# A change to a kernel

A Trainium2 kernel in raw Bass. Each change is traced through the code before it is run; then its result is given, and at the end why.

## The inputs

From the reference program:

~~~python
kernel_name = 'mk_xattn_ffn_d1_seqx_r2_7ed6f2'
~~~

The reference program's inputs, by name, type and shape:

~~~text
x: float32 [16, 224, 512]
ctx_1024: float32 [16, 750, 512]
L0_xattn_Wq: float32 [512, 512]
L0_xattn_Wk: float32 [512, 512]
L0_xattn_Wv: float32 [512, 512]
L0_xattn_Wo: float32 [512, 512]
L0_ffn_W_sw: float32 [512, 8]
L0_ffn_b_sw: float32 [8]
L0_ffn_W1: float32 [8, 512, 2048]
L0_ffn_b1: float32 [8, 2048]
L0_ffn_W2: float32 [8, 2048, 512]
L0_ffn_b2: float32 [8, 512]
~~~

## The kernel

This version passes the check below. Parts that the changes do not touch are left out, as marked.

~~~python
from contextlib import ExitStack
import concourse.bass as bass
from concourse import mybir
ALU = mybir.AluOpType
ACT = mybir.ActivationFunctionType
AX_X = mybir.AxisListType.X
F32 = mybir.dt.float32
F32R = mybir.dt.float32r
BF16 = mybir.dt.bfloat16
I32 = mybir.dt.int32
U32 = mybir.dt.uint32
P = 128
EPS = 1e-5
STRETCH = 2.0 ** 0.5 / 1.41421
NOWHERE = 65536.0
C_ID, C_LOW, C_ONE, C_BASE, C_RANK, C_TOK, C_END = 0, 128, 240, 352, 368, 384, 386
def wait_alone(eng, sem, count, settled):
    if not isinstance(count, int):
        count = eng.compute_val(count)
        eng.wait_ge(settled, 1)
    eng.wait_ge(sem, count)
def later(eng, sem, count):
    if not (isinstance(count, int) and count <= 0):
        eng.wait_ge(sem, count)
MID_LINKS = 37
class Links:
    def __init__(self, eng, sem):
        self.eng, self.sem, self.base, self.n = eng, sem, 0, 0
# ... lines 29 to 31 left out
    def count(self):
        return self.base + self.n
    def done(self):
        self.eng.wait_ge(self.sem, self.count())
class Shapes:
    def __init__(self, x, ctx_t, w1, w2):
        self.B, self.L, self.D = x.shape
        self.S = ctx_t.shape[3]
# ... lines 40 to 45 left out
        self.TP = 112
        self.NT = self.L // self.TP
        self.KC = self.D // P
        self.SP = 125
        self.NS = self.S // self.SP
        self.G = self.H // 4
        self.HALF = self.S // 2
        self.ROW = 2 * self.D + 4
def attention_phase(nc, sh, x, ctx_t, wk_t, wv_t, wq_t, wo_t, w_sw, b_sw, consts, slots, out):
    B, L, D, S, KC, G, NS, TP, NT = sh.B, sh.L, sh.D, sh.S, sh.KC, sh.G, sh.NS, sh.TP, sh.NT
    SP, HALF, HD, ROW, E, CAP, T = sh.SP, sh.HALF, sh.HD, sh.ROW, sh.E, sh.CAP, sh.T
    NI = G * NS
    SCALE = float(HD) ** -0.5
    KQ = 12 * 16
    with ExitStack() as ctx:
        def sb(name, shape, dt=F32):
            return ctx.enter_context(nc.sbuf_tensor(name, shape, dt))
        def sem(name):
            return ctx.enter_context(nc.semaphore(name))
        ps_s = ctx.enter_context(nc.psum_tensor("ps_scores", [P, 2, 2, 512], F32))
        ps_o = ctx.enter_context(nc.psum_tensor("ps_o", [P, 512], F32))
        ps_a = ctx.enter_context(nc.psum_tensor("ps_a", [P, 512], F32))
        ps_b = ctx.enter_context(nc.psum_tensor("ps_b", [P, 512], F32))
        ps_c = ctx.enter_context(nc.psum_tensor("ps_c", [P, 512], F32))
        w_hl = {n: sb(f"w{n}_hl", [P, 2, KC, D], F32R) for n in "kvqo"}
# ... lines 71 to 77 left out
        raw = sb("ctx_raw", [P, 2, S])
        ctx_hl = sb("ctx_hl", [P, 2, KC, S], F32R)
        v_sb = sb("v_sb", [P, NS, D])
        kq_hl = sb("kq_hl", [P, 2, 2, 4 * L], F32R)
        k_st = sb("k_st", [P, 2, 4, S], F32R)
        q_st = sb("q_st", [P, 4, G, L], F32R)
# ... lines 84 to 92 stand in the diff
        mv1 = sb("mv1", [TP, NT, 2])
        mv2 = sb("mv2", [TP, NT, 2])
        var1 = sb("var1", [TP, NT])
        var2 = sb("var2", [TP, NT])
        rstd1 = sb("rstd1", [TP, NT])
# ... lines 98 to 107 left out
        posb = sb("posb", [TP, NT, E])
        eoff = sb("eoff", [TP, NT, E])
        cum = sb("cum", [TP, E])
        red = sb("red", [TP, 12, NT])
        slot_i = sb("slot_i", [TP, NT], I32)
# ... lines 113 to 119 stand in the diff
        qst_in = sem("qst_in")
        sent = sem("sent")
        k_proj, v_proj, q_proj = sem("k_proj"), sem("v_proj"), sem("q_proj")
        xn_turned, wo_out, x2_turned = sem("xn_turned"), sem("wo_out"), sem("x2_turned")
        logits_out, pos_out = sem("logits_out"), sem("pos_out")
        scores_out, pv_out = sem("scores_out"), sem("pv_out")
        w_hi, w_lo = sem("w_hi"), sem("w_lo")
        ctx_hi, ctx_lo = sem("ctx_hi"), sem("ctx_lo")
        k_hi, k_lo, q_hi, q_lo = sem("k_hi"), sem("k_lo"), sem("q_hi"), sem("q_lo")
        xnt_hi, xnt_lo, o_hi, o_lo = sem("xnt_hi"), sem("xnt_lo"), sem("o_hi"), sem("o_lo")
        x2t_hi, x2t_lo = sem("x2t_hi"), sem("x2t_lo")
        v_ready, probs_ready = sem("v_ready"), sem("probs_ready")
        router_sig = sem("router_sig")
        prep, mhalf_set = sem("prep"), sem("mhalf_set")
        cleared = sem("cleared")
        var1_ready, var2_ready = sem("var1_ready"), sem("var2_ready")
        rstd1_ready, rstd2_ready = sem("rstd1_ready"), sem("rstd2_ready")
        xn_ready, x2_ready, xn2_ready = sem("xn_ready"), sem("x2_ready"), sem("xn2_ready")
        z_ready, hot_ready, rows_ready = sem("z_ready"), sem("hot_ready"), sem("rows_ready")
        dve_link, pool_link = sem("dve_link"), sem("pool_link")
# ... lines 140 to 152 stand in the diff
            if not (isinstance(count, int) and count <= 0):
                hold(eng, s, count)
        def x_rows(b):
            return x[b].rearrange("(i p) d -> p i d", p=TP)
        block = ctx.enter_context(nc.Block())
# ... lines 158 to 210 stand in the diff
            body(B - 1, last=True)
        @block.gpsimd
        def _(pool):
            link = Links(pool, pool_link)
# ... lines 215 to 224 stand in the diff
                hold(pool, pool_link, link.count())
                nc.gpsimd.tensor_tensor(rstd[:], var[:], mhalf[:], ALU.pow).then_inc(done, 1)
            def scatter(r):
                hold(pool, rows_ready, r + 1)
                for i in range(NT):
                    nc.gpsimd.indirect_dma_start(
                        out=slots, out_offset=bass.IndirectOffsetOnAxis(ap=slot_i[:, i:i + 1].bitcast(U32), axis=0),
                        in_=rows[:, i, :], in_offset=None, bounds_check=T - 1, oob_is_err=False).then_inc(sent, 16)
                for i in range(NT):
                    nc.gpsimd.indirect_dma_start(
                        out=out, out_offset=bass.IndirectOffsetOnAxis(ap=drop_i[:, i:i + 1].bitcast(U32), axis=0),
                        in_=xn2[:, i, :], in_offset=None, bounds_check=T - 1, oob_is_err=False).then_inc(sent, 16)
# ... lines 237 to 239 left out
            hold(pool, cleared, 2)
            n = T // TP // 4
            for q in range(4):
                dst = slots[q * n * TP:(q + 1) * n * TP, :].rearrange("(i p) c -> p i c", p=TP)
                pool.dma_start(dst, rows[:, 0:1, :].broadcast_to([TP, n, ROW])).then_inc(sent, 16)
            def body(b, first=False, last=False):
# ... lines 246 to 253 stand in the diff
            assert link.n == 2
            with pool.Fori(1, B - 1) as b:
                link.base, link.n = 2 * b, 0
                body(b)
            link.base, link.n = 2 * (B - 1), 0
            body(B - 1, last=True)
            inverse_std(var2_ready, rstd2_ready, mv2, var2, rstd2, B - 1)
            scatter(B - 1)
            hold(pool, sent, 64 * (B + 1))
        @block.scalar
# ... lines 264 to 292 stand in the diff
                nc.scalar.activation(probs[0:SP, i % 3].rearrange("p (a h) l -> p a (h l)", a=2),
                                     ps_s[0:SP, i % 2, :, 0:2 * L], ACT.Sigmoid).then_inc(probs_ready, 1)
            def attended(b, g):
                act.wait_ge(pv_out, NI * b + NS * (g + 1))
                nc.scalar.copy(o_hl[:, 0, g, :], ps_o[:, 0:L]).then_inc(o_hi, 1)
            def router(r):
# ... lines 299 to 317 stand in the diff
                    if i in (2, 5, 8, 11):
# ... lines 319 to 334 stand in the diff
            v = nc.vector
            link = Links(dve, dve_link)
            def less(dst, whole, hi, scale=None):
                if scale is None:
# ... lines 339 to 352 stand in the diff
                for i in range(NT):
                    link(v.bn_stats(st[:, i, :], src(i)))
                hold(dve, dve_link, link.count())
                for i in range(NT):
                    ins = v.bn_aggr(mv[:, i, :], st[:, i, :])
                    if i < NT - 1:
# ... lines 359 to 366 stand in the diff
                                    ALU.subtract, ALU.mult).then_inc(xn_ready, 1)
# ... lines 368 to 375 stand in the diff
                less(tok_hl[:, 1, :, cols], source[:, 0:KC * TP].rearrange("p (c t) -> p c t", t=TP),
                     tok_hl[:, 0, :, cols]).then_inc(done, 1)
# ... lines 378 to 393 stand in the diff
            def norm2(r):
                dve.wait_ge(rstd2_ready, r + 1)
                for i in range(NT):
                    v.tensor_scalar(xn2[:, i, :], rows[:, i, D:2 * D], mv2[:, i, 0:1], rstd2[:, i:i + 1],
                                    ALU.subtract, ALU.mult).then_inc(xn2_ready, 1)
# ... lines 399 to 404 left out
            def choose(r, bank):
# ... lines 406 to 420 left out
                v.tensor_tensor(hot16[:], cand[:], wide(best), ALU.is_equal).then_inc(hot_ready, 1)
                link(v.tensor_tensor(hot[:], cand[:], wide(best), ALU.is_equal))
            def scale_tokens(r):
# ... lines 424 to 442 left out
            def place_tokens(r, bank):
# ... lines 444 to 461 left out
                link(v.tensor_copy(rows[:, :, 2 * D].bitcast(I32), token))
                link(v.tensor_scalar(token, token, float(L), None, ALU.add))
                link(v.tensor_tensor(xn2[:, 0, :], rows[:, 0, 0:D], rows[:, 0, D:2 * D], ALU.add))
                link.done()
                v.tensor_tensor(xn2[:, 1, :], rows[:, 1, 0:D], rows[:, 1, D:2 * D], ALU.add).then_inc(rows_ready, 1)
# ... lines 467 to 477 stand in the diff
            v.tensor_copy(sw_hl[:, :, 0:E], sw_raw[:]).then_inc(prep, 1)
            dve.wait_ge(prep, 4)
            less(sw_hl[:, :, E:2 * E], sw_raw[:], sw_hl[:, :, 0:E]).then_inc(prep, 1)
            v.tensor_copy(low16[:], cst[0:TP, C_LOW:C_LOW + TP]).then_inc(prep, 1)
            v.tensor_copy(one16[:], cst[0:TP, C_ONE:C_ONE + TP]).then_inc(prep, 1)
            def body(b, first=False, last=False):
                k_split(b, 0, 0)
                k_split(b, 0, 1)
# ... lines 486 to 524 stand in the diff
                link.base, link.n = start + MID_LINKS * (b - 1), 0
                body(b)
# ... lines 527 to 541 stand in the diff
            def project_k(b, g, h, part=None):
                bank = k_bank(g, h)
                chunks = range(KC) if part is None else ((0,), (1, 2), (3,))[part]
                for k in chunks:
                    if g == 0 and h == 0:
                        pe.wait_ge(ctx_lo, 4 * b + k + 1)
                    for n, (a, c) in enumerate(three):
                        last = mm(bank[:, 0:HALF + 1], w_hl["k"][:, a, k, g * P:(g + 1) * P],
                                  ctx_hl[:, c, k, h * (HALF - 1):h * (HALF - 1) + HALF + 1],
                                  start=(k == 0 and n == 0), stop=(k == KC - 1 and n == 2))
                if part in (None, 2):
                    last.then_inc(k_proj, 1)
            def project_v(b, t):
                for k in range(KC):
                    for n, (a, c) in enumerate(three):
# ... lines 557 to 569 stand in the diff
                        last = mm(bank[0:TP, :], o_hl[:, a, g, i * TP:(i + 1) * TP], w_hl["o"][:, c, g, :],
                                  start=(g == 0 and n == 0), stop=(g == G - 1 and n == 2))
                last.then_inc(wo_out, 1)
            def turn(src, i, bank, done):
                for k in range(KC):
                    last = nc.tensor.transpose(bank[:, k * TP:(k + 1) * TP], src[:, i, k * P:(k + 1) * P], ident)
                last.then_inc(done, 1)
            def scores(b, i):
                g, t = divmod(i, NS)
                if t == 0:
                    pe.wait_ge(kst_in[g % 2], KQ * (2 * b + g // 2 + 1))
                if i == 0:
                    pe.wait_ge(qst_in, KQ * (b + 1))
# ... lines 583 to 588 left out
            def attend(b, i):
                g, t = divmod(i, NS)
                if i == 0:
                    pe.wait_ge(v_ready, NS * (b + 1))
# ... lines 593 to 600 left out
            def route(r, bank):
                pe.wait_ge(x2t_lo, 2 * r + 2)
                for i in range(NT):
                    for k in range(KC):
                        for a in (0, 1):
                            last = mm(bank[0:TP, i * P:(i + 1) * P], tok_hl[:, a, k, i * TP:(i + 1) * TP],
                                      sw_hl[:, k, :], start=(k == 0 and a == 0), stop=(k == KC - 1 and a == 1))
                last.then_inc(logits_out, 1)
            def count(r, bank):
                pe.wait_ge(hot_ready, r + 1)
                mm(bank[0:TP, 0:E], low16[:], hot16[:, 0, :], start=True, stop=True)
                mm(bank[0:TP, E:2 * E], low16[:], hot16[:, 1, :], start=True, stop=False)
# ... lines 613 to 689 stand in the diff
                attend(b, NI - 1)
# ... lines 691 to 708 stand in the diff
    NF = FC // P
    FT = CH * NF
    with ExitStack() as ctx:
        def sb(name, shape, dt=F32):
            return ctx.enter_context(nc.sbuf_tensor(name, shape, dt))
        def sem(name):
            return ctx.enter_context(nc.semaphore(name))
# ... lines 716 to 733 left out
        cst_in = sem("cst_in2")
# ... lines 735 to 745 left out
        def hold(eng, s, count):
            wait_alone(eng, s, count, b1_scaled)
# ... lines 748 to 754 left out
        def _(sp):
# ... lines 756 to 761 left out
            def load_slots(e):
                after(sp, xs_turned, KC * e)
                sp.dma_start(xs_in[:], slot_rows(e)[:, :, 0:D]).then_inc(xs_in_s, 16)
            def load_residual(e):
                after(sp, res_ready, 2 * e)
                sp.dma_start(res[:], slot_rows(e)[:, :, D:ROW]).then_inc(res_in, 16)
                sp.dma_start(b2_sb[:, 0, :], b2[e].partition_broadcast(TP)).then_inc(b2_in, 16)
            load_slots(0)
            sp.dma_start(idt[:], consts[0:TP, C_ID:C_ID + TP]).then_inc(cst_in, 16)
            sp.dma_start(b1_sb[:], b1).then_inc(cst_in, 16)
# ... lines 772 to 774 left out
            def body(e, last=False):
                for c in range(4, CH):
                    load_chunk(e, c)
                    if c == 5 and not last:
                        load_slots(e + 1)
                if not last:
                    for c in range(4):
                        load_chunk(e + 1, c)
                    load_residual(e + 1)
# ... lines 784 to 787 left out
        def _(pool):
# ... lines 789 to 799 left out
            def body(e, first=False):
                split_w2(e, 0)
                split_w2(e, 1)
                if not first:
                    store(e - 1)
                hold(pool, res_in, 16 * (e + 1))
                hold(pool, b2_in, 16 * (e + 1))
                if not first:
                    hold(pool, stored, 16 * NST * e)
                nc.gpsimd.tensor_copy(tok[:], res[:, :, D].bitcast(I32)).then_inc(res_ready, 1)
                nc.gpsimd.tensor_tensor(res_b[:], res[:, :, 0:D], b2_sb[:, 0:1, :].broadcast_to([TP, NST, D]),
                                        ALU.add).then_inc(res_ready, 1)
                for c in range(2, CH):
                    split_w2(e, c)
# ... lines 814 to 819 left out
        def _(act):
            act.wait_ge(cst_in, 32)
            nc.scalar.activation(b1s[:], b1_sb[:], ACT.Copy, scale=STRETCH).then_inc(b1_scaled, 1)
            act.wait_ge(b1_scaled, 1)
            def split_w1(e, c):
# ... lines 825 to 827 left out
                nc.scalar.copy(w1_hl[:, c % 2, 0], w1_raw[:, c % 4]).then_inc(w1_hi, 1)
            def split_slots(e):
                for k in range(KC):
                    act.wait_ge(xs_turned, KC * e + k + 1)
                    nc.scalar.copy(xs_hl[:, 0, k, :], ps_h[:, k, 0:CAP]).then_inc(xs_hi, 1)
# ... lines 833 to 839 left out
            def body(e, last=False):
                for c in range(CH):
                    if not (last and c == CH - 1):
                        split_w1(e + (c + 1) // CH, (c + 1) % CH)
                    for f in (NF * c, NF * c + 1):
                        gelu(e, f)
                    if c == CH - 1 and not last:
                        split_slots(e + 1)
# ... lines 848 to 854 left out
        def _(dve):
            v = nc.vector
            def less(dst, whole, hi):
                return v.tensor_tensor(dst, whole, hi.bitcast(F32), ALU.subtract)
            def split_w1(e, c):
                dve.wait_ge(w1_hi, CH * e + c + 1)
                less(w1_hl[:, c % 2, 1], w1_raw[:, c % 4], w1_hl[:, c % 2, 0]).then_inc(w1_lo, 1)
            def split_w2(e, c):
                dve.wait_ge(w2_hi, CH * e + c + 1)
                less(w2_hl[:, c % 2, 1], w2_raw[:, c % 4], w2_hl[:, c % 2, 0]).then_inc(w2_lo, 1)
            def split_slots(e):
                for k in range(KC):
                    dve.wait_ge(xs_hi, KC * e + k + 1)
                    less(xs_hl[:, 1, k, :], ps_h[:, k, 0:CAP], xs_hl[:, 0, k, :]).then_inc(xs_lo, 1)
# ... lines 869 to 881 left out
            def body(e, first=False, last=False):
                for c in range(CH):
                    if not (last and c == CH - 1):
                        split_w1(e + (c + 1) // CH, (c + 1) % CH)
                    split_w2(e, c)
                    for f in (NF * c, NF * c + 1):
                        split_hidden(e, f)
                    if c == 0 and not first:
                        results(e - 1)
                    if c == CH - 1 and not last:
                        split_slots(e + 1)
# ... lines 893 to 900 left out
        def _(pe):
            mm = nc.tensor.matmul
# ... lines 903 to 937 left out
            def body(e, last=False):
                for c in range(CH - 2):
                    hidden(e, c + 1)
                    outputs(e, c)
                hidden(e, CH - 1)
                outputs(e, CH - 2, (0,))
                if not last:
                    turn_slots(e + 1)
                outputs(e, CH - 2, (1,))
                if not last:
                    hidden(e + 1, 0)
                outputs(e, CH - 1)
# ... lines 950 to 974 left out
def kernel(x, ctx_1024, L0_xattn_Wq, L0_xattn_Wk, L0_xattn_Wv, L0_xattn_Wo, L0_ffn_W_sw, L0_ffn_b_sw,
# ... lines 976 to 979 left out
    B, L, D = x.shape
    S = ctx_1024.shape[1]
    E, _, F = L0_ffn_W1.shape
    KC, CH = D // P, F // 256
# ... lines 984 to 1005 left out
~~~

## The check

Each version is built for the chip and then run in the instruction-level simulator with its race detector on. The run must end, and the outputs must be finite and agree with the reference within bounds. A version can fail by a data race, a semaphore race, a deadlock, NaN or inf, wrong values, a read of memory that it has not written, or a refusal by the build. The simulator fills memory that was never written with NaN and refuses most reads of bytes that still belong to an earlier tile. The race detector takes semaphore waits and drains, with what follows from them, as order. Queue order serves between TensorE's matmuls and transposes, except in the row-tile case below; on another engine it does not order a compute instruction's write after an earlier compute instruction's read, whatever the distance. It also counts as data races, when nothing orders them, two engines on one PSUM bank and 32-partition quadrant, reads included; two matmuls from different row tiles of one tiling mode into one bank and quadrant; and two Pool instructions in which different Q7 cores both read or both write the same 16 partitions, the cores being counted from each operand's start partition. A wait on an engine's compute instruction covers its earlier compute instructions. Most reads of SBUF or PSUM bytes last written under another tensor's name are refused, padding included.

## Change 1, to the kernel above

~~~diff
--- before.py
+++ after.py
@@ -84,9 +84,12 @@
         probs = sb("probs", [P, 3, 4, L])
         tok_hl = sb("tok_hl", [P, 2, KC, L], F32R)
         o_hl = sb("o_hl", [P, 2, G, L], F32R)
-        x_in = sb("x_in", [TP, NT, D])
-        x_res = sb("x_res", [TP, NT, D])
-        rows = sb("rows", [TP, NT, ROW])
+        x_in_all = sb("x_in", [P, NT, D])
+        x_in = x_in_all[0:TP]
+        x_res_all = sb("x_res", [P, NT, D])
+        x_res = x_res_all[0:TP]
+        rows_all = sb("rows", [P, NT, ROW])
+        rows = rows_all[0:TP]
         xn2 = sb("xn2", [TP, NT, D])
         st1 = sb("st1", [TP, NT, 6])
         st2 = sb("st2", [TP, NT, 6])
@@ -113,7 +116,7 @@
         drop_i = sb("drop_i", [TP, NT], I32)
         cst_in = sem("cst_in")
         w_in = [sem(f"w_in{i}") for i in range(4)]
-        raw_in = [sem("raw_in0"), sem("raw_in1")]
+        raw_in = [sem(f"raw_in{k}") for k in range(4)]
         x_in_s = sem("x_in_s")
         xres_in = sem("xres_in")
         kst_in = [sem("kst_in0"), sem("kst_in1")]
@@ -140,13 +143,23 @@
         ident = cst[0:TP, C_ID:C_ID + TP]
         three = ((0, 0), (0, 1), (1, 0))
         w_order = (("k", wk_t), ("v", wv_t), ("q", wq_t), ("o", wo_t))
-        w_tmp = (v_sb[:, 0:4, :], probs[:, :, :, :].rearrange("p a h l -> p (a h l)")[:, 0:KC * D].rearrange("p (c d) -> p c d", d=D))
+        def as_weights(t, dims):
+            return t.rearrange(f"p {dims} -> p ({dims})")[:, 0:KC * D].rearrange("p (c d) -> p c d", d=D)
+        w_tmp = (v_sb[:, 0:4, :], as_weights(probs[:], "a b c"), as_weights(rows_all[:], "a b"),
+                 as_weights(probs[:], "a b c"))
+        K_BUF, Q_BUF = (0, 0, 1, 0), 1
+        def ctx_raw(k):
+            return raw[:, k, :] if k < 2 else (x_in_all, x_res_all)[k - 2][:].rearrange("p i d -> p (i d)")[:, 0:S]
         def k_bank(g, h):
-            return ((ps_a, ps_b), (ps_b, ps_c), (ps_b, ps_c), (ps_a, ps_b))[g][h]
+            return ((ps_a, ps_b), (ps_b, ps_c), (ps_b, ps_a), (ps_c, ps_a))[g][h]
         def v_bank(t):
-            return (ps_c, ps_a, ps_b, ps_b, ps_c, ps_a)[t]
-        def q_bank(i):
-            return (ps_c, ps_a)[i]
+            return (ps_b, ps_c, ps_a, ps_a, ps_b, ps_c)[t]
+        def turn_bank(b, i):
+            return ((ps_a, ps_b) if isinstance(b, int) and b == 0 else (ps_b, ps_c))[i]
+        def q_bank(b, i):
+            return ((ps_c, ps_a) if isinstance(b, int) and b == 0 else (ps_a, ps_b))[i]
+        x2_bank = (ps_a, ps_c)
+        o_bank = (ps_c, ps_a)
         def hold(eng, s, count):
             wait_alone(eng, s, count, mhalf_set)
         def after(eng, s, count):
@@ -158,53 +171,57 @@
         @block.sync
         def _(sp):
             sp.dma_start(w_tmp[0], wk_t).then_inc(w_in[0], 16)
-            sp.dma_start(raw[:, 0, :], ctx_t[0, 0]).then_inc(raw_in[0], 16)
-            sp.dma_start(raw[:, 1, :], ctx_t[0, 1]).then_inc(raw_in[1], 16)
-            sp.dma_start(x_in[:], x_rows(0)).then_inc(x_in_s, 16)
+            for k in range(KC):
+                sp.dma_start(ctx_raw(k), ctx_t[0, k]).then_inc(raw_in[k], 16)
+            sp.dma_start(w_tmp[1], wv_t).then_inc(w_in[1], 16)
+            sp.dma_start(x_in, x_rows(0)).then_inc(x_in_s, 16)
+            sp.dma_start(w_tmp[2], wq_t).then_inc(w_in[2], 16)
             sp.dma_start(cst[:], consts).then_inc(cst_in, 16)
-            sp.dma_start(w_tmp[1], wv_t).then_inc(w_in[1], 16)
             sp.dma_start(sw_raw[:], w_sw).then_inc(cst_in, 16)
             sp.dma_start(bsw[:], b_sw.partition_broadcast(TP)[:, None, :].broadcast_to([TP, NT, E])).then_inc(cst_in, 16)
-            for k in (2, 3):
-                hold(sp, ctx_lo, k - 1)
-                sp.dma_start(raw[:, k % 2, :], ctx_t[0, k]).then_inc(raw_in[k % 2], 16)
-            for n in (2, 3):
-                hold(sp, w_lo, n - 1)
-                sp.dma_start(w_tmp[n % 2], w_order[n][1]).then_inc(w_in[n], 16)
+            hold(sp, w_lo, 2)
+            sp.dma_start(w_tmp[3], wo_t).then_inc(w_in[3], 16)
             def stack_k(b, g):
                 hold(sp, k_lo, 8 * b + 2 * g + 2)
                 after(sp, scores_out, NI * b + NS * (g - 1))
                 for j in range(4):
                     for s, part in enumerate((0, 0, 1)):
                         sp.dma_start(k_st[32 * s:32 * s + 32, g % 2, j, :].bitcast(F32),
-                                     kq_hl[32 * j:32 * j + 32, g % 2, part, 0:S].bitcast(F32)).then_inc(kst_in[g % 2], 16)
+                                     kq_hl[32 * j:32 * j + 32, K_BUF[g], part, 0:S].bitcast(F32)).then_inc(kst_in[g % 2], 16)
             def stack_q(b):
                 hold(sp, q_lo, 2 * b + 2)
                 after(sp, scores_out, NI * b)
                 for j in range(4):
                     for s, part in enumerate((0, 1, 0)):
                         sp.dma_start(q_st[32 * s:32 * s + 32, j, :, :].rearrange("p g l -> p (g l)").bitcast(F32),
-                                     kq_hl[32 * j:32 * j + 32, 0, part, :].bitcast(F32)).then_inc(qst_in, 16)
+                                     kq_hl[32 * j:32 * j + 32, Q_BUF, part, :].bitcast(F32)).then_inc(qst_in, 16)
             def body(b, last=False, first=False):
+                if not first:
+                    stack_q(b)
+                stack_k(b, 0)
                 if not last:
                     for k in (0, 1):
-                        hold(sp, ctx_lo, 4 * b + k + 3)
-                        sp.dma_start(raw[:, k, :], ctx_t[b + 1, k]).then_inc(raw_in[k], 16)
-                stack_k(b, 0)
+                        hold(sp, ctx_lo, 4 * b + k + 1)
+                        sp.dma_start(ctx_raw(k), ctx_t[b + 1, k]).then_inc(raw_in[k], 16)
+                    hold(sp, ctx_lo, 4 * b + 3)
+                    hold(sp, xn_turned, 2 * b + 2)
+                    sp.dma_start(x_in, x_rows(b + 1)).then_inc(x_in_s, 16)
+                if first:
+                    stack_q(b)
+                else:
+                    hold(sp, x2_ready, 2 * b)
+                if not last:
+                    hold(sp, ctx_lo, 4 * b + 4)
+                    sp.dma_start(ctx_raw(3), ctx_t[b + 1, 3]).then_inc(raw_in[3], 16)
                 stack_k(b, 1)
+                stack_k(b, 2)
                 if not last:
-                    hold(sp, xn_turned, 2 * b + 2)
-                    sp.dma_start(x_in[:], x_rows(b + 1)).then_inc(x_in_s, 16)
-                stack_q(b)
-                stack_k(b, 2)
+                    hold(sp, xn_turned, 2 * b + 4)
+                    sp.dma_start(ctx_raw(2), ctx_t[b + 1, 2]).then_inc(raw_in[2], 16)
                 stack_k(b, 3)
                 if not last:
-                    for k in (2, 3):
-                        hold(sp, ctx_lo, 4 * b + k + 3)
-                        sp.dma_start(raw[:, k - 2, :], ctx_t[b + 1, k]).then_inc(raw_in[k - 2], 16)
-                if not first:
-                    hold(sp, x2_ready, 2 * b)
-                sp.dma_start(x_res[:], x_rows(b)).then_inc(xres_in, 16)
+                    hold(sp, ctx_lo, 4 * b + 8)
+                sp.dma_start(x_res, x_rows(b)).then_inc(xres_in, 16)
             body(0, first=True)
             with sp.Fori(1, B - 1) as b:
                 body(b)
@@ -215,10 +232,10 @@
             nc.gpsimd.memset(mhalf[:], -0.5).then_inc(mhalf_set, 1)
             def split_hi(b):
                 for k in range(KC):
-                    hold(pool, raw_in[k % 2], 16 * (2 * b + k // 2 + 1))
+                    hold(pool, raw_in[k], 16 * (b + 1))
                     if k == 0:
                         after(pool, k_proj, 8 * b)
-                    nc.gpsimd.tensor_copy(ctx_hl[:, 0, k, :], raw[:, k % 2, :]).then_inc(ctx_hi, 1)
+                    nc.gpsimd.tensor_copy(ctx_hl[:, 0, k, :], ctx_raw(k)).then_inc(ctx_hi, 1)
             def inverse_std(ready, done, mv, var, rstd, n):
                 hold(pool, ready, n + 1)
                 link(nc.gpsimd.tensor_scalar(var[:], mv[:, :, 1], EPS, None, ALU.add))
@@ -246,8 +263,8 @@
                 if not first:
                     inverse_std(var2_ready, rstd2_ready, mv2, var2, rstd2, b - 1)
                 if not last:
+                    inverse_std(var1_ready, rstd1_ready, mv1, var1, rstd1, b + 1)
                     split_hi(b + 1)
-                    inverse_std(var1_ready, rstd1_ready, mv1, var1, rstd1, b + 1)
                 if not first:
                     scatter(b - 1)
             body(0, first=True)
@@ -264,29 +281,32 @@
         def _(act):
             for n, (name, _) in enumerate(w_order):
                 act.wait_ge(w_in[n], 16)
-                nc.scalar.copy(w_hl[name][:, 0], w_tmp[n % 2]).then_inc(w_hi, 1)
+                nc.scalar.copy(w_hl[name][:, 0], w_tmp[n]).then_inc(w_hi, 1)
             def k_split(b, g, h):
                 if h == 0:
-                    later(act, kst_in[g % 2], KQ * (2 * b + g // 2))
-                    if g == 2:
+                    if g == 0:
+                        later(act, kst_in[1], KQ * 2 * b)
+                    elif g == 1:
+                        act.wait_ge(kst_in[0], KQ * (2 * b + 1))
+                    elif g == 2:
                         act.wait_ge(qst_in, KQ * (b + 1))
+                    else:
+                        act.wait_ge(kst_in[1], KQ * (2 * b + 1))
                 act.wait_ge(k_proj, 8 * b + 2 * g + h + 1)
                 bank = k_bank(g, h)
-                nc.scalar.copy(kq_hl[:, g % 2, 0, h * HALF:(h + 1) * HALF], bank[:, h:h + HALF]).then_inc(k_hi, 1)
+                nc.scalar.copy(kq_hl[:, K_BUF[g], 0, h * HALF:(h + 1) * HALF], bank[:, h:h + HALF]).then_inc(k_hi, 1)
             def turned(b, i, source, done, sem_in):
                 act.wait_ge(sem_in, 2 * b + i + 1)
                 dst = tok_hl[:, 0, :, i * TP:(i + 1) * TP]
                 nc.scalar.copy(dst, source[:, 0:KC * TP].rearrange("p (c t) -> p c t", t=TP)).then_inc(done, 1)
             def values(b, t):
                 act.wait_ge(v_proj, NS * b + t + 1)
-                if isinstance(b, int) and b == 0 and t < 4:
-                    act.wait_ge(w_lo, 3)
                 nc.scalar.copy(v_sb[0:SP, t, :], v_bank(t)[0:SP, :]).then_inc(v_ready, 1)
             def queries(b, i):
                 act.wait_ge(q_proj, 2 * b + i + 1)
-                if i == 0:
-                    act.wait_ge(kst_in[0], KQ * (2 * b + 1))
-                nc.scalar.activation(kq_hl[:, 0, 0, 2 * L * i:2 * L * (i + 1)], q_bank(i)[:, 0:2 * L],
+                if i == 0 and not (isinstance(b, int) and b == 0):
+                    act.wait_ge(kst_in[0], KQ * 2 * b)
+                nc.scalar.activation(kq_hl[:, Q_BUF, 0, 2 * L * i:2 * L * (i + 1)], q_bank(b, i)[:, 0:2 * L],
                                      ACT.Copy, scale=SCALE).then_inc(q_hi, 1)
             def sigmoid(b, i):
                 act.wait_ge(scores_out, NI * b + i + 1)
@@ -299,19 +319,20 @@
                 act.wait_ge(z_ready, r + 1)
                 nc.scalar.activation(sgp[:], zed[:], ACT.Sigmoid).then_inc(router_sig, 1)
                 nc.scalar.activation(sgn[:], zed[:], ACT.Sigmoid, scale=-1.0).then_inc(router_sig, 1)
-            def body(b, first=False):
-                for g in (0, 1):
-                    k_split(b, g, 0)
-                    k_split(b, g, 1)
-                turned(b, 0, ps_a, xnt_hi, xn_turned)
-                turned(b, 1, ps_b, xnt_hi, xn_turned)
+            def body(b, first=False, last=False):
+                k_split(b, 0, 0)
+                k_split(b, 0, 1)
                 for t in (0, 1, 2):
                     values(b, t)
-                queries(b, 0)
-                queries(b, 1)
+                k_split(b, 1, 0)
+                k_split(b, 1, 1)
                 for t in (3, 4, 5):
                     values(b, t)
                 if first:
+                    for i in range(NT):
+                        turned(0, i, turn_bank(0, i), xnt_hi, xn_turned)
+                    for i in range(2):
+                        queries(0, i)
                     act.wait_ge(w_lo, 4)
                 for i in range(NI):
                     sigmoid(b, i)
@@ -319,16 +340,21 @@
                         k_split(b, 2 + i // 6, (i // 3) % 2)
                     if i in (7, 13, 19):
                         attended(b, i // 6 - 1)
-                    if not first and i in (14, 16):
-                        turned(b - 1, i // 16, (ps_c, ps_a)[i // 16], x2t_hi, x2_turned)
-                    if not first and i == 20:
+                    if not first and i in (0, 1):
+                        turned(b - 1, i, x2_bank[i], x2t_hi, x2_turned)
+                    if not first and i == 9:
                         router(b - 1)
+                    if not last and i in (12, 13):
+                        turned(b + 1, i - 12, turn_bank(b + 1, i - 12), xnt_hi, xn_turned)
+                    if not last and i in (15, 17):
+                        queries(b + 1, i // 17)
                 attended(b, G - 1)
             body(0, first=True)
-            with act.Fori(1, B) as b:
+            with act.Fori(1, B - 1) as b:
                 body(b)
-            turned(B - 1, 0, ps_b, x2t_hi, x2_turned)
-            turned(B - 1, 1, ps_c, x2t_hi, x2_turned)
+            body(B - 1, last=True)
+            turned(B - 1, 0, ps_c, x2t_hi, x2_turned)
+            turned(B - 1, 1, ps_b, x2t_hi, x2_turned)
             router(B - 1)
         @block.vector
         def _(dve):
@@ -339,14 +365,11 @@
                     return v.tensor_tensor(dst, whole, hi.bitcast(F32), ALU.subtract)
                 return v.scalar_tensor_tensor(out=dst, in0=whole, scalar=scale, in1=hi.bitcast(F32),
                                               op0=ALU.mult, op1=ALU.subtract)
-            v.memset(rows[:, 0, 0:2 * D], 0.0).then_inc(cleared, 1)
-            v.memset(rows[:, 0, 2 * D:ROW].bitcast(I32), int(NOWHERE)).then_inc(cleared, 1)
             v.memset(cum[:], 0.0).then_inc(prep, 1)
-            v.memset(rows[:, 1, 2 * D:ROW].bitcast(I32), 0).then_inc(prep, 1)
-            def split_lo(b):
-                for k in range(KC):
+            def split_lo(b, chunks=range(KC)):
+                for k in chunks:
                     dve.wait_ge(ctx_hi, 4 * b + k + 1)
-                    less(ctx_hl[:, 1, k, :], raw[:, k % 2, :], ctx_hl[:, 0, k, :]).then_inc(ctx_lo, 1)
+                    less(ctx_hl[:, 1, k, :], ctx_raw(k), ctx_hl[:, 0, k, :]).then_inc(ctx_lo, 1)
             def norm_stats(src, st, mv, ready, waits=()):
                 for s, c in waits:
                     later(dve, s, c)
@@ -359,8 +382,9 @@
                         link(ins)
                     else:
                         ins.then_inc(ready, 1)
+            def norm1_stats(b):
+                norm_stats(lambda i: x_in[:, i, :], st1, mv1, var1_ready, ((x_in_s, 16 * (b + 1)),))
             def norm1(b):
-                norm_stats(lambda i: x_in[:, i, :], st1, mv1, var1_ready, ((x_in_s, 16 * (b + 1)),))
                 dve.wait_ge(rstd1_ready, b + 1)
                 for i in range(NT):
                     v.tensor_scalar(x_in[:, i, :], x_in[:, i, :], mv1[:, i, 0:1], rstd1[:, i:i + 1],
@@ -368,8 +392,8 @@
             def k_split(b, g, h):
                 dve.wait_ge(k_hi, 8 * b + 2 * g + h + 1)
                 cols = slice(h * HALF, (h + 1) * HALF)
-                less(kq_hl[:, g % 2, 1, cols], k_bank(g, h)[:, h:h + HALF],
-                     kq_hl[:, g % 2, 0, cols]).then_inc(k_lo, 1)
+                less(kq_hl[:, K_BUF[g], 1, cols], k_bank(g, h)[:, h:h + HALF],
+                     kq_hl[:, K_BUF[g], 0, cols]).then_inc(k_lo, 1)
             def turned(b, i, source, ready, done):
                 dve.wait_ge(ready, 2 * b + i + 1)
                 cols = slice(i * TP, (i + 1) * TP)
@@ -378,16 +402,16 @@
             def queries(b, i):
                 dve.wait_ge(q_hi, 2 * b + i + 1)
                 cols = slice(2 * L * i, 2 * L * (i + 1))
-                less(kq_hl[:, 0, 1, cols], q_bank(i)[:, 0:2 * L], kq_hl[:, 0, 0, cols], SCALE).then_inc(q_lo, 1)
+                less(kq_hl[:, Q_BUF, 1, cols], q_bank(b, i)[:, 0:2 * L], kq_hl[:, Q_BUF, 0, cols], SCALE).then_inc(q_lo, 1)
             def attended(b, g):
                 dve.wait_ge(o_hi, G * b + g + 1)
                 less(o_hl[:, 1, g, :], ps_o[:, 0:L], o_hl[:, 0, g, :]).then_inc(o_lo, 1)
-            def residual(r, i):
+            def residual(r, i, banks=o_bank):
                 if i == 0:
                     dve.wait_ge(sent, 64 * (r + 1))
                     dve.wait_ge(xres_in, 16 * (r + 1))
                 dve.wait_ge(wo_out, 2 * r + i + 1)
-                v.tensor_tensor(rows[:, i, D:2 * D], (ps_c, ps_a)[i][0:TP, 0:D], x_res[:, i, :],
+                v.tensor_tensor(rows[:, i, D:2 * D], banks[i][0:TP, 0:D], x_res[:, i, :],
                                 ALU.add).then_inc(x2_ready, 1)
             def norm2_stats(r):
                 norm_stats(lambda i: rows[:, i, D:2 * D], st2, mv2, var2_ready, ((x2_ready, 2 * r + 2),))
@@ -467,11 +491,17 @@
             split_lo(0)
             dve.wait_ge(w_hi, 1)
             less(w_hl["k"][:, 1], w_tmp[0], w_hl["k"][:, 0]).then_inc(w_lo, 1)
+            norm1_stats(0)
             norm1(0)
             for n in (1, 2, 3):
                 name = w_order[n][0]
                 dve.wait_ge(w_hi, n + 1)
-                less(w_hl[name][:, 1], w_tmp[n % 2], w_hl[name][:, 0]).then_inc(w_lo, 1)
+                less(w_hl[name][:, 1], w_tmp[n], w_hl[name][:, 0]).then_inc(w_lo, 1)
+                if name == "q":
+                    dve.wait_ge(w_lo, 3)
+                    v.memset(rows[:, 0, 0:2 * D], 0.0).then_inc(cleared, 1)
+                    v.memset(rows[:, 0, 2 * D:ROW].bitcast(I32), int(NOWHERE)).then_inc(cleared, 1)
+                    v.memset(rows[:, 1, 2 * D:ROW].bitcast(I32), 0).then_inc(prep, 1)
             dve.wait_ge(cst_in, 48)
             v.memset(sw_hl[:].bitcast(I32), 0).then_inc(prep, 1)
             dve.wait_ge(prep, 3)
@@ -486,39 +516,47 @@
                 if not first:
                     residual(b - 1, 0)
                     residual(b - 1, 1)
+                    norm2_stats(b - 1)
+                    if not last:
+                        norm1_stats(b + 1)
+                    norm2(b - 1)
+                    if not last:
+                        norm1(b + 1)
                 k_split(b, 1, 0)
                 k_split(b, 1, 1)
-                turned(b, 0, ps_a, xnt_hi, xnt_lo)
-                turned(b, 1, ps_b, xnt_hi, xnt_lo)
-                if not first:
-                    norm2_stats(b - 1)
-                queries(b, 0)
-                queries(b, 1)
-                if not first:
-                    norm2(b - 1)
+                if first:
+                    for i in range(NT):
+                        turned(0, i, turn_bank(0, i), xnt_hi, xnt_lo)
+                    for i in range(2):
+                        queries(0, i)
+                    norm1_stats(1)
+                    norm1(1)
+                else:
+                    turned(b - 1, 0, x2_bank[0], x2t_hi, x2t_lo)
                 k_split(b, 2, 0)
+                if not first:
+                    turned(b - 1, 1, x2_bank[1], x2t_hi, x2t_lo)
                 k_split(b, 2, 1)
                 attended(b, 0)
+                if not first:
+                    choose(b - 1, ps_b)
                 k_split(b, 3, 0)
+                if not first:
+                    scale_tokens(b - 1)
                 k_split(b, 3, 1)
+                if not last:
+                    turned(b + 1, 0, turn_bank(b + 1, 0), xnt_hi, xnt_lo)
                 attended(b, 1)
-                if not first:
-                    turned(b - 1, 0, ps_c, x2t_hi, x2t_lo)
-                    turned(b - 1, 1, ps_a, x2t_hi, x2t_lo)
                 if not last:
-                    split_lo(b + 1)
-                if not first:
-                    choose(b - 1, ps_b)
+                    turned(b + 1, 1, turn_bank(b + 1, 1), xnt_hi, xnt_lo)
+                    split_lo(b + 1, (0, 1))
+                    queries(b + 1, 0)
+                    split_lo(b + 1, (2, 3))
+                    queries(b + 1, 1)
                 attended(b, 2)
-                if not first:
-                    scale_tokens(b - 1)
-                if not last:
-                    norm1(b + 1)
                 if not first:
                     place_tokens(b - 1, ps_c)
                 attended(b, 3)
-            links = []
-            links.append(link.n)
             body(0, first=True)
             start = link.n
             with dve.Fori(1, B - 1) as b:
@@ -527,15 +565,15 @@
                 assert link.n == MID_LINKS, link.n
             link.base, link.n = start + MID_LINKS * (B - 2), 0
             body(B - 1, last=True)
-            residual(B - 1, 0)
-            residual(B - 1, 1)
+            residual(B - 1, 0, (ps_b, ps_a))
+            residual(B - 1, 1, (ps_b, ps_a))
             norm2_stats(B - 1)
             norm2(B - 1)
-            turned(B - 1, 0, ps_b, x2t_hi, x2t_lo)
-            turned(B - 1, 1, ps_c, x2t_hi, x2t_lo)
+            turned(B - 1, 0, ps_c, x2t_hi, x2t_lo)
+            turned(B - 1, 1, ps_b, x2t_hi, x2t_lo)
             choose(B - 1, ps_a)
             scale_tokens(B - 1)
-            place_tokens(B - 1, ps_b)
+            place_tokens(B - 1, ps_c)
         @block.tensor
         def _(pe):
             mm = nc.tensor.matmul
@@ -557,13 +595,15 @@
                         last = mm(v_bank(t)[0:SP, :], ctx_hl[:, a, k, t * SP:(t + 1) * SP], w_hl["v"][:, c, k, :],
                                   start=(k == 0 and n == 0), stop=(k == KC - 1 and n == 2))
                 last.then_inc(v_proj, 1)
-            def project_q(b, i):
-                for g in (2 * i, 2 * i + 1):
+            def project_q(b, i, parts=(0, 1)):
+                for part in parts:
+                    g = 2 * i + part
                     for k in range(KC):
                         for n, (a, c) in enumerate(three):
-                            last = mm(q_bank(i)[:, (g % 2) * L:(g % 2 + 1) * L], w_hl["q"][:, a, k, g * P:(g + 1) * P],
+                            last = mm(q_bank(b, i)[:, part * L:(part + 1) * L], w_hl["q"][:, a, k, g * P:(g + 1) * P],
                                       tok_hl[:, c, k, :], start=(k == 0 and n == 0), stop=(k == KC - 1 and n == 2))
-                last.then_inc(q_proj, 1)
+                if 1 in parts:
+                    last.then_inc(q_proj, 1)
             def project_o(r, i, bank):
                 for g in range(G):
                     for n, (a, c) in enumerate(three):
@@ -613,77 +653,95 @@
                 mm(bank[0:TP, E:2 * E], one16[:], hot16[:, 0, :], start=False, stop=True)
                 mm(bank[0:TP, 2 * E:3 * E], one16[:], hot16[:, 0, :], start=True, stop=False)
                 mm(bank[0:TP, 2 * E:3 * E], one16[:], hot16[:, 1, :], start=False, stop=True).then_inc(pos_out, 1)
-            def body(b, first=False):
+            def body(b, first=False, last=False):
                 if first:
                     pe.wait_ge(w_lo, 1)
+                else:
+                    pe.wait_ge(q_lo, 2 * b + 1)
                 project_k(b, 0, 0)
+                if not first:
+                    pe.wait_ge(q_lo, 2 * b + 2)
                 project_k(b, 0, 1)
                 if not first:
                     pe.wait_ge(o_lo, G * b)
-                    project_o(b - 1, 0, ps_c)
+                    project_o(b - 1, 0, o_bank[0])
                     pe.wait_ge(k_lo, 8 * b + 1)
-                    project_o(b - 1, 1, ps_a)
+                    project_o(b - 1, 1, o_bank[1])
+                else:
+                    pe.wait_ge(w_lo, 2)
                 pe.wait_ge(k_lo, 8 * b + 2)
+                project_v(b, 0)
+                if not first:
+                    pe.wait_ge(x2_ready, 2 * b - 1)
+                project_v(b, 1)
+                if not first:
+                    pe.wait_ge(x2_ready, 2 * b)
+                project_v(b, 2)
+                pe.wait_ge(v_ready, NS * b + 1)
                 project_k(b, 1, 0)
-                if not first:
-                    pe.wait_ge(x2_ready, 2 * b - 1)
+                pe.wait_ge(v_ready, NS * b + 2)
                 project_k(b, 1, 1)
-                if first:
-                    pe.wait_ge(k_lo, 1)
-                    pe.wait_ge(cst_in, 48)
-                else:
-                    pe.wait_ge(x2_ready, 2 * b)
-                pe.wait_ge(xn_ready, 2 * b + 1)
-                turn(x_in, 0, ps_a, xn_turned)
-                pe.wait_ge(k_lo, 8 * b + 3)
-                pe.wait_ge(xn_ready, 2 * b + 2)
-                turn(x_in, 1, ps_b, xn_turned)
-                if first:
-                    pe.wait_ge(w_lo, 2)
-                pe.wait_ge(k_lo, 8 * b + 4)
-                project_v(b, 0)
-                pe.wait_ge(xnt_lo, 2 * b + 1)
-                project_v(b, 1)
-                pe.wait_ge(xnt_lo, 2 * b + 2)
-                project_v(b, 2)
-                if first:
-                    pe.wait_ge(w_lo, 3)
-                pe.wait_ge(v_ready, NS * b + 1)
-                project_q(b, 0)
-                pe.wait_ge(v_ready, NS * b + 2)
-                project_q(b, 1)
                 pe.wait_ge(v_ready, NS * b + 3)
                 project_v(b, 3)
-                pe.wait_ge(q_lo, 2 * b + 1)
+                pe.wait_ge(k_lo, 8 * b + 3)
                 project_v(b, 4)
-                pe.wait_ge(q_lo, 2 * b + 2)
+                pe.wait_ge(k_lo, 8 * b + 4)
                 project_v(b, 5)
+                if first:
+                    pe.wait_ge(cst_in, 48)
+                    for i in range(NT):
+                        pe.wait_ge(xn_ready, i + 1)
+                        pe.wait_ge(v_ready, 4 + i)
+                        turn(x_in, i, turn_bank(0, i), xn_turned)
+                    pe.wait_ge(w_lo, 3)
+                    pe.wait_ge(v_ready, 6)
+                    pe.wait_ge(xnt_lo, 2)
+                    project_q(0, 0)
+                    project_q(0, 1)
                 for i in range(NI):
                     scores(b, i)
-                    if i < 12:
+                    if not first:
                         if i == 0:
                             pe.wait_ge(v_ready, NS * b + 4)
+                            pe.wait_ge(xn2_ready, 2 * b - 1)
+                            turn(xn2, 0, x2_bank[0], x2_turned)
+                            pe.wait_ge(v_ready, NS * b + 5)
+                        if i == 1:
+                            pe.wait_ge(v_ready, NS * b + 6)
+                            pe.wait_ge(xn2_ready, 2 * b)
+                            turn(xn2, 1, x2_bank[1], x2_turned)
                         if i == 3:
-                            pe.wait_ge(v_ready, NS * b + 5)
+                            pe.wait_ge(x2t_lo, 2 * b - 1)
                         if i == 6:
-                            pe.wait_ge(v_ready, NS * b + 6)
-                        if i == 9:
                             pe.wait_ge(k_lo, 8 * b + 5)
+                            route(b - 1, ps_b)
+                    elif i == 3:
+                        pe.wait_ge(q_lo, 2)
+                    if i == 9:
+                        pe.wait_ge(k_lo, 8 * b + 6)
+                    if i < 12:
                         project_k(b, 2 + i // 6, (i // 3) % 2, i % 3)
-                    if not first:
+                    if not last:
+                        if i == 12:
+                            if first:
+                                pe.wait_ge(k_lo, 5)
+                            else:
+                                pe.wait_ge(hot_ready, b)
+                            pe.wait_ge(xn_ready, 2 * b + 3)
+                            turn(x_in, 0, turn_bank(b + 1, 0), xn_turned)
+                        if i == 13:
+                            pe.wait_ge(k_lo, 8 * b + 7)
+                            pe.wait_ge(xn_ready, 2 * b + 4)
+                            turn(x_in, 1, turn_bank(b + 1, 1), xn_turned)
                         if i == 14:
-                            pe.wait_ge(k_lo, 8 * b + 6)
-                            pe.wait_ge(xn2_ready, 2 * b - 1)
-                            turn(xn2, 0, ps_c, x2_turned)
-                        if i == 16:
+                            pe.wait_ge(k_lo, 8 * b + 8)
+                            pe.wait_ge(xnt_lo, 2 * b + 4)
+                        if 14 <= i < 18:
+                            project_q(b + 1, (i - 14) // 2, (i % 2,))
+                    if not first and i == 18:
+                        if last:
                             pe.wait_ge(k_lo, 8 * b + 7)
-                            pe.wait_ge(xn2_ready, 2 * b)
-                            turn(xn2, 1, ps_a, x2_turned)
-                        if i == 17:
-                            pe.wait_ge(k_lo, 8 * b + 8)
-                            route(b - 1, ps_b)
-                        if i == 22:
-                            count(b - 1, ps_c)
+                        count(b - 1, ps_c)
                     if i >= 2:
                         attend(b, i - 2)
                 attend(b, NI - 2)
@@ -691,18 +749,20 @@
             body(0, first=True)
             pe.wait_ge(w_lo, 4)
             pe.wait_ge(prep, 7)
-            with pe.Fori(1, B) as b:
+            with pe.Fori(1, B - 1) as b:
                 body(b)
+            body(B - 1, last=True)
             r = B - 1
+            pe.wait_ge(k_lo, 8 * B)
             pe.wait_ge(o_lo, G * B)
-            project_o(r, 0, ps_c)
+            project_o(r, 0, ps_b)
             project_o(r, 1, ps_a)
             pe.wait_ge(xn2_ready, 2 * r + 1)
-            turn(xn2, 0, ps_b, x2_turned)
+            turn(xn2, 0, ps_c, x2_turned)
             pe.wait_ge(xn2_ready, 2 * r + 2)
-            turn(xn2, 1, ps_c, x2_turned)
+            turn(xn2, 1, ps_b, x2_turned)
             route(r, ps_a)
-            count(r, ps_b)
+            count(r, ps_c)
 def expert_phase(nc, sh, w1, w2, b1, b2, consts, slots, out):
     D, KC, TP, ROW, E, CAP, T, CH, FC = sh.D, sh.KC, sh.TP, sh.ROW, sh.E, sh.CAP, sh.T, sh.CH, sh.FC
     NST = CAP // TP
~~~

### Trace

1. The diff, hunk by hunk.
   - Buffers: `x_in`, `x_res` and `rows` become 112-partition views of 128-partition tensors.
   - Semaphores: `raw_in` grows from two to four.
   - Helpers: `w_tmp` gets four entries, in `v_sb`, `probs`, `rows_all` and `probs`. `ctx_raw(k)` maps k=2 to `x_in_all` and k=3 to `x_res_all`. `K_BUF` and `Q_BUF` are new, and the bank maps change.
   - sync: the preamble DMAs lose two hold loops and gain `hold(sp, w_lo, 2)`. The body is reordered.
   - gpsimd: `split_hi` waits on `raw_in[k]`, and `inverse_std` for norm1 moves ahead of `split_hi(b + 1)`.
   - scalar: the staging waits change, the xn turns and queries move one trip earlier, and the last trip is peeled.
   - vector: the `rows` memsets move after the "q" split, norm1 is divided, and the order changes.
   - tensor: the order and bank waits change, `project_q` is divided, and the tail banks change.

2. Shapes and views. `as_weights(rows_all[:], "a b")` flattens [128, 2, ROW]. KC = D/128 and ROW = 2·D+4. The four context chunks give KC = 4 and D = 512, so a row holds 2·1028 = 2056 elements and 2048 are taken. NS is 6, because `v_bank` has six entries, so S = 6·125 = 750. `x_in_all` flattens to 1024 columns, and 0:750 fits. The wider partition count adds no bytes per partition. All of these are SBUF operands of copies, subtractions and DMAs, which is legal.

3. Do the two users of `probs` as weights collide? `w_tmp[1]` is loaded first. Its reads are ACT's `w_hi` copy and DVE's subtraction, which raises `w_lo` to 2. `hold(sp, w_lo, 2)` stands before the `w_tmp[3]` load. DVE waited for `w_hi` 2 before that subtraction, so both reads are covered. The first sigmoid follows `act.wait_ge(w_lo, 4)`. This place is ordered.

4. `rows_all` as `w_tmp[2]`. The "q" split ends with `dve.wait_ge(w_lo, 3)` and only then come the three memsets. ACT's read is behind `w_hi` 3. Pool's clearing DMA reads row 0 after `hold(pool, cleared, 2)`, and both halves of that row have been written by then. `prep` still counts cum, rows 1 and sw_hl as 3. The `w_lo` wait needs nothing from Pool, so no cycle forms here.

5. `v_sb` as `w_tmp[0]`. `values(0, t)` lost its `w_lo` 3 wait. PE waits `w_lo` 1 and 2 before `project_v(0, 0)`, and ACT waits `v_proj`, so the old weights have been read before the overwrite.

6. The context chunks at the start. The new preamble issues, in this order:
   - `for k in range(KC): sp.dma_start(ctx_raw(k), ctx_t[0, k]).then_inc(raw_in[k], 16)`
   - `sp.dma_start(w_tmp[1], wv_t).then_inc(w_in[1], 16)`
   - `sp.dma_start(x_in, x_rows(0)).then_inc(x_in_s, 16)`

   For k=2 the first destination is `x_in_all`, partitions 0..127, columns 0..749. The third destination is the same tensor, partitions 0..111, columns 0..1023. The overlap is 112 partitions by 750 columns.

7. Does anything order those two writes? Between them stands only another `dma_start`, which carries no wait. No `hold(sp, raw_in[2], 16)` or `hold(sp, ctx_lo, 3)` is printed, and this hunk is contiguous. The Trainium skill's DMA page ("Two DMAs through the same engine are not ordered") states that placing both on one queue is no substitute for waiting on the first one's completion semaphore. The two writes are unordered.

8. Do the readers have cover? Pool's `split_hi(0)` at k=2 waits `raw_in[2]` 16 and copies `ctx_raw(2)`. DVE's `split_lo(0)` at k=2 waits `ctx_hi` 3 and reads the same bytes. The load of x has no wait on `ctx_hi` or `ctx_lo`, so it can land before, during or after both reads. `norm1_stats(0)` waits `x_in_s` 16, which orders it after the x load but does not order that load after the context reads. The overlap is also a write racing reads.

9. The middle trips of the same buffer. At b=0 the body holds `ctx_lo` 3 and `xn_turned` 2 before `x_in` is loaded with x(1). The refill `ctx_raw(2)` for trip 1 waits `xn_turned` 4, which covers the turns of x(1). At b=1 the waits are `ctx_lo` 7 and `xn_turned` 4. The body therefore guards what the preamble leaves bare.

10. `x_res_all` with k=3. The refill for trip 1 holds `ctx_lo` 4, and the x_res load at the end of body 0 holds `ctx_lo` 8. In trip 1 `hold(sp, x2_ready, 2)` precedes the next refill, so both residual reads are done. For the last trip `x2_ready` 2(B-1) is held and no refill is made. This buffer is covered.

11. `kq_hl` slots. Slot 0 takes g=0, 1 and 3; slot 1 takes the queries and g=2. g=1 waits `kst_in[0]` at KQ·(2b+1), after stack 0. g=3 waits `kst_in[1]` at KQ·(2b+1), after stack 1. g=2 waits `qst_in`. Queries of trip b wait `kst_in[0]` at KQ·2b, after stack 2 of trip b-1. g=0 waits `kst_in[1]` at KQ·2b, after stack 3. Each count names the proper reader.

12. PSUM banks, briefly. At b=0, `turn_bank(0, 0)` is ps_a, last read by value 3, and PE waits `v_ready` 4. `turn_bank(0, 1)` is ps_b, last used by value 4, with `v_ready` 5. `project_q(0, 0)` in ps_c waits `v_ready` 6. For b≥1, `project_k(b, 0, 0)` in ps_a waits `q_lo` 2b+1 and the next in ps_b waits 2b+2. The tail's `project_o` waits `k_lo` 8B. No clash shows.

13. Progress at the start. ACT waits on `w_in[3]`, which needs `w_lo` 2. DVE reaches that after `norm1(0)`, which needs Pool's first inverse_std. That call lies in left-out lines and its place is not printed. In body 0, DVE's `norm1_stats(1)` needs `xn_turned` 2, and PE gives that without needing trip 1. No cycle is visible. The link count per trip keeps the same calls, so the `MID_LINKS` assertion still sees 37.

14. Weighing. Staging of weights, the `kq_hl` slots, the traced PSUM banks and the `x_res` reuse all close. The preamble load of x over context chunk 2 does not: two DMA writes, and two engines' reads against the second, have no wait between them on any schedule. Wrong context values could follow, but the race detector meets the unordered overlap first. The forecast is a data race in `x_in_all` at the start of the kernel.

Verdict before the run: it fails with a data race (chance of passing: 3 in 100).

### Result

The version failed with a data race.

~~~text
RaceCondition: Single-core race (core 0)
WRITE(x_in) without proper synchronization with prior op WRITE(x_in) that updates raw_in2 to 16, but this WRITE only waited on raw_in2 >= 0. Both are SDMA packets (numbered per (queue, engine) ring, over the whole run, in the order their producers registered them): prior is packets on HWDGE queue of SP (qSPDynamicHW) engines 0,1,2,3,4,5,6,7,8,9,10,11,12,13,14,15 (#3 on engine 0); current is packets on HWDGE queue of SP (qSPDynamicHW) engines 0,1,2,3,4,5,6,7,8,9,10,11,12,13,14,15 (#6 on engine 0): the two DMAs spray these bytes over their engines differently (or the simulator does not know whic [cut]
Prior Instruction I-55 :  SP DMACopy out=[dt.float32@x_in_set:[[1024, 128], [1, 750]]] in=[dt.float32@ctx_t_set+192000:[[750, 128], [1, 750]]] queue=qSPDynamicHW mode=Copy oob_is_err=True cce_op=AluOpType.bypass single_packet=False ant_dge_precooked=True  update:S[raw_in2]+=16
Current Instruction I-58 :  SP DMACopy out=[dt.float32@x_in_set:[[1024, 112], [512, 2], [1, 512]]] in=[dt.float32@x_set:[[512, 112], [57344, 2], [1, 512]]] queue=qSPDynamicHW mode=Copy oob_is_err=True cce_op=AluOpType.bypass single_packet=False ant_dge_precooked=True  update:S[x_in_s]+=16
~~~

## Trying a fix

Steps 6 to 8 found this fault. Prior I-55 is the load of `ctx_raw(2)` that raises `raw_in2` to 16; current I-58 is the first x load into the same `x_in`, waiting on `raw_in2 >= 0`. The repair must order that load behind both chunk 2 readers, which `ctx_lo` 3 does.

~~~diff
--- before.py
+++ after.py
@@ -175,9 +175,10 @@
                 sp.dma_start(ctx_raw(k), ctx_t[0, k]).then_inc(raw_in[k], 16)
             sp.dma_start(w_tmp[1], wv_t).then_inc(w_in[1], 16)
-            sp.dma_start(x_in, x_rows(0)).then_inc(x_in_s, 16)
             sp.dma_start(w_tmp[2], wq_t).then_inc(w_in[2], 16)
             sp.dma_start(cst[:], consts).then_inc(cst_in, 16)
             sp.dma_start(sw_raw[:], w_sw).then_inc(cst_in, 16)
             sp.dma_start(bsw[:], b_sw.partition_broadcast(TP)[:, None, :].broadcast_to([TP, NT, E])).then_inc(cst_in, 16)
+            hold(sp, ctx_lo, 3)
+            sp.dma_start(x_in, x_rows(0)).then_inc(x_in_s, 16)
             hold(sp, w_lo, 2)
             sp.dma_start(w_tmp[3], wo_t).then_inc(w_in[3], 16)
~~~

`ctx_lo` 3 follows DVE's read of chunk 2, which waited for `ctx_hi` 3 and so for Pool's copy and `raw_in[2]`. DVE runs `split_lo(0)` before `norm1_stats(0)`, so the wait closes no cycle; the load must stay ahead of `hold(sp, w_lo, 2)`, because the second `w_lo` follows `norm1(0)`. No count or space changes. The remaining risk is a fault of the large reordering that stopping at the start has hidden; the traced banks and slots speak against one. Chance of passing: 84 in 100.

The patched version passed the check.

The run confirms that the x load, held on `ctx_lo` 3, no longer meets chunk 2, and that the start makes progress; the patched version was not run on a chip. This cures the fault. The load is issued after those of `w_tmp[2]`, `cst`, `sw_raw` and `bsw`, and its overlap with the splitting of chunks 0 to 2 is given up. That the hold closes no cycle also rests on left-out lines: Pool must run `split_hi(0)` before its first `inverse_std`, which needs the x load, and the place of both calls is not printed. The run shows that the order serves. The shared buffers stay, and the printed code shows no other place to mend.

## Why change 1 failed

Before the change `x_in` held x alone, and the context chunks went to `raw`, so the first load of x needed no wait. The rule that decides the case comes from the Trainium skill's DMA page: two DMAs on one queue are not ordered in their writes, and only the full completion count shows that data has landed. On a chip the x load could overwrite the chunk before or while it is split, or be partly overwritten by it, giving wrong values; not run there.

The trace in hindsight. The forecast was right, by the true cause. Steps 6 and 7 decided it. Step 8's second half, that the x load also races the reads by Pool and DVE, follows from the code but was not reported; the patched version closes it with the same hold. One detail of step 7 is false: between the two writes stand two `dma_start` calls, the load of context chunk 3 and that of `w_tmp[1]`, not one. Neither carries a wait, so the conclusion stands. Step 4's remark that the `w_lo` wait needs nothing from Pool is also false: the subtraction that raises `w_lo` to 3 follows `norm1(0)` on DVE, which waits for Pool's `rstd1_ready`. The passing run shows that no cycle comes of it in the repaired order. The passing run agrees with steps 3, 4, 5, 10, 11 and 12, whose code it keeps, and settles step 13's doubt about progress at the start for the repaired order. Step 13 leaned on left-out lines for Pool's first `inverse_std` and on an uncounted claim that the links still come to 37; the passing build, whose assertion is the same, bears the latter out.

To carry over. When a change stages other data in an existing buffer, check the preamble's first load of that buffer as well as the loop body: each DMA that writes it must be ordered after the earlier DMA and after that data's last readers, even when both DMAs are issued from one queue. A wait on the last reader serves for both when that reader itself waited for the earlier DMA and for the other readers, as `ctx_lo` 3 does here.
